# A change to a kernel

A Trainium2 kernel in Tile for eight cores. Each change is traced through the code before it is run; then its result is given, and at the end why.

## The inputs

From the reference program:

~~~python
kernel_name = 'mk_adaln_d1_jaxref_r4_eddf33'
~~~

The reference program's inputs, by name, type and shape, before any split over the cores:

~~~text
L0_attn_x: bfloat16 [16, 1024, 256]
L0_attn_q_w: bfloat16 [256, 256]
L0_attn_q_b: bfloat16 [256]
L0_attn_k_w: bfloat16 [256, 256]
L0_attn_k_b: bfloat16 [256]
L0_attn_v_w: bfloat16 [256, 256]
L0_attn_v_b: bfloat16 [256]
L0_attn_o_w: bfloat16 [256, 256]
L0_attn_o_b: bfloat16 [256]
L0_ffn_w_gate: bfloat16 [704, 256]
L0_ffn_w_up: bfloat16 [704, 256]
L0_ffn_w_down: bfloat16 [256, 704]
L0_c: bfloat16 [16, 256]
L0_wmod: bfloat16 [256, 1536]
~~~

## The kernel

This version passes the check below. Lines that stand in the diff are not repeated here, as marked.

~~~python
import numpy as np
import concourse.bass as bass
import concourse.tile as tile
from concourse import mybir
from contextlib import ExitStack
F32 = mybir.dt.float32
BF = mybir.dt.bfloat16
F16 = mybir.dt.float16
I32 = mybir.dt.int32
I16 = mybir.dt.int16
ACT = mybir.ActivationFunctionType
OP = mybir.AluOpType
X = mybir.AxisListType.X
D, H, HD, S, I = 256, 16, 16, 1024, 704
CR = 63
def input_shard_spec():
    ax = ("core_a", "core_b", "hbm")
    return {
        "L0_attn_x": (ax, None, None),
        "L0_c": (ax, None),
        "L0_ffn_w_gate": (ax, None),
        "L0_ffn_w_up": (ax, None),
        "L0_ffn_w_down": (ax, None),
    }
def _consts(nc):
    slopes = np.array([(2.0 ** -0.5) * (2.0 ** -0.5) ** i for i in range(H)], np.float32)
    pos = np.arange(S, dtype=np.float32)
    ali = slopes[:, None] * pos[None, :]
    hi = ali.astype(np.float16)
    lo = (ali - hi.astype(np.float32)).astype(np.float16)
    kaug = np.zeros((2, 2, 16, 8, 512), np.float16)
    qaug = np.zeros((2, 16, 8, 512), np.float16)
    for h in range(H):
        for c in range(2):
            kaug[c, h % 2, 0, h // 2] = hi[h, 512 * c:512 * c + 512]
            kaug[c, h % 2, 1, h // 2] = lo[h, 512 * c:512 * c + 512]
            kaug[c, h % 2, 15, h // 2] = 1.0
        qaug[h % 2, 0, h // 2] = 1.0
        qaug[h % 2, 1, h // 2] = 1.0
    p = np.arange(64)[:, None]
    f = np.arange(128)[None, :]
    B = -60000.0
    msk = np.stack([np.where(f > p, B, 0.0), np.where(f > p + 64, B, 0.0),
                    np.where(p > f, B, 0.0), np.where(p + 64 > f, B, 0.0)], 1)
    msk = np.concatenate([msk, msk], 0).astype(np.float16)
    i64 = np.concatenate([np.eye(64), np.eye(64)], 0).astype(np.float16)
    c = {}
    c["kaug"] = nc.inline_tensor(kaug, name="c_kaug")
    c["qaug"] = nc.inline_tensor(qaug, name="c_qaug")
    c["msk"] = nc.inline_tensor(msk, name="c_msk")
    c["i64"] = nc.inline_tensor(i64, name="c_i64")
    c["id32"] = nc.inline_tensor(np.eye(128, dtype=np.float32), name="c_id32")
    c["id16"] = nc.inline_tensor(np.eye(128, dtype=np.float16), name="c_id16")
    c["nid16"] = nc.inline_tensor((-np.eye(128)).astype(np.float16), name="c_nid16")
    return c
def kernel(tc, ins, outs):
    nc = tc.nc
    V, G, A, PE, SP = nc.vector, nc.gpsimd, nc.scalar, nc.tensor, nc.sync
    consts = _consts(nc)
    x_in, c_in = ins["L0_attn_x"], ins["L0_c"]
    out = outs[0]
    with ExitStack() as es:
# ... lines 63 to 72 stand in the diff
        SP.dma_start(cs[:], c_in[:, :])
        xs = []
        for b in range(2):
            xt = cp.tile([128, 8, D], BF, name=f"xt{b}")
            xs.append(xt)
        def load_x(b, q):
            SP.dma_start(xs[b][:, 4 * q:4 * q + 4, :], x_in[b, 512 * q:512 * q + 512, :].rearrange("(t p) f -> p t f", p=128))
        load_x(0, 0)
        wm = cp.tile([128, 2, 6 * D], BF, name="wm")
        A.dma_start(wm[:], ins["L0_wmod"].rearrange("(k p) f -> p k f", p=128))
        id32 = cp.tile([128, 128], F32, name="id32")
        id16 = cp.tile([128, 128], F16, name="id16")
        nid16 = cp.tile([128, 128], F16, name="nid16")
        msk = cp.tile([128, 4, 128], F16, name="msk")
        i64 = cp.tile([128, 64], F16, name="i64")
        A.dma_start(id32[:], consts["id32"][:, :])
        SP.dma_start(id16[:], consts["id16"][:, :])
        wns = {}
        for nm in ("k", "q", "v", "o"):
            wn = wp.tile([128, 2, D], BF, name="wn", bufs=3)
            (A if nm in "qk" else SP).dma_start(wn[:], ins[f"L0_attn_{nm}_w"].rearrange("(k p) f -> p k f", p=128))
            wns[nm] = wn
        bcol = cp.tile([128, 3, 2], BF, name="bcol")
        for i, nm in enumerate(("q", "k", "v")):
            SP.dma_start(bcol[:, i, :], ins[f"L0_attn_{nm}_b"].rearrange("(k p) -> p k", p=128))
        SP.dma_start(nid16[:], consts["nid16"][:, :])
        SP.dma_start(msk[:], consts["msk"][:, :, :])
        SP.dma_start(i64[:], consts["i64"][:, :])
        idb = cp.tile([128, 128], BF, name="idb")
        V.tensor_copy(idb[:], id16[:])
        zero = cp.tile([128, 136], F16, name="zero")
        V.memset(zero[:], 0.0)
        QA, KA, VA = {}, {}, {}
        def alloc_attn(b, c):
            qa = bp.tile([128, 8, 512], F16, name="QA", bufs=2)
            ka = bp.tile([128, 8, 512], F16, name="KA", bufs=3)
            va = bp.tile([128, 4, H, HD + 1], F16, name="VA", bufs=4)
            for j in range(2):
                SP.dma_start(qa[64 * j + 48:64 * j + 64, :, :], consts["qaug"][j, :, :, :])
                SP.dma_start(ka[64 * j + 48:64 * j + 64, :, :], consts["kaug"][c, j, :, :, :])
            G.memset(va[:, :, :, HD:HD + 1], 1.0)
            QA[b, c], KA[b, c], VA[b, c] = qa, ka, va
        ct = cp.tile([2, D], F32, name="ct")
        A.activation(ct[:], cs[:], ACT.Tanh, scale=0.5)
        V.scalar_tensor_tensor(ct[:], ct[:], 1.0, cs[:], op0=OP.add, op1=OP.mult)
        c2 = ct
        V.tensor_scalar(c2[:], ct[:], 128.0, None, op0=OP.mult)
        sT = cp.tile([128, 2, 2], F32, name="sT")
        p0 = ps([128, 2, 2])
        for k in range(2):
            PE.transpose(p0[:, k, :], c2[:, 128 * k:128 * k + 128], id32[0:2, 0:2])
        V.tensor_copy(sT[:], p0[:])
        sH = cp.tile([128, 2, 2], F16, name="sH")
        sL = cp.tile([128, 2, 2], F16, name="sL")
        V.tensor_copy(sH[:], sT[:])
        V.tensor_sub(sL[:], sT[:], sH[:])
        modT = cp.tile([128, 4, 2], F32, name="modT")
        for m in range(4):
            p0 = ps([128, 2])
            n = 0
            for k in range(2):
                for s_ in (sH, sL):
                    PE.matmul(p0[:], lhsT=wm[:, k, 128 * m:128 * m + 128], rhs=s_[:, k, :], start=n == 0, stop=n == 3)
                    n += 1
            V.tensor_scalar(modT[:, m, :], p0[:], 1.0 / 256, 1.0 if m >= 2 else 0.0, op0=OP.mult, op1=OP.add)
        ones = cp.tile([128, 128], F16, name="ones")
        V.memset(ones[:], 1.0)
        wT = {}
        def load_wT(nm):
            t = cp.tile([128, 2, D], BF, name=f"w{nm}T")
            p0 = ps([128, 2, D], BF)
            for k in range(2):
                for m in range(2):
                    PE.transpose(p0[:, k, 128 * m:128 * m + 128], wns[nm][:, m, 128 * k:128 * k + 128], idb[:])
            if nm == "q":
                A.activation(t[:], p0[:], ACT.Copy, scale=0.25)
            else:
                A.activation(t[:], p0[:], ACT.Copy)
            wT[nm] = t
        for nm in ("k", "q", "v"):
            load_wT(nm)
# ... lines 154 to 166 stand in the diff
            nb = wp.tile([128, 4], F32, name="lnb")
            V.tensor_scalar(v[:, :nt], mv[:, :nt, 1], 1e-5, None, op0=OP.add)
            V.tensor_scalar(y[:, :nt].bitcast(I32), v[:, :nt].bitcast(I32), 1, None, op0=OP.logical_shift_right)
            V.tensor_scalar(y[:, :nt].bitcast(I32), y[:, :nt].bitcast(I32), -1.0, float(0x5F3759DF), op0=OP.mult, op1=OP.add)
            for _ in range(3):
                V.tensor_tensor(a[:, :nt], y[:, :nt], y[:, :nt], op=OP.mult)
                V.scalar_tensor_tensor(a[:, :nt], a[:, :nt], -0.5, v[:, :nt], op0=OP.mult, op1=OP.mult)
# ... lines 174 to 222 stand in the diff
            mx = wp.tile([128, 2, 2, 4, W], F32, name=f"mx{c}")
            for g2 in range(2):
                g = 2 * gg + g2
                for t in range(4):
                    for cc in range(W):
# ... lines 228 to 234 stand in the diff
                            if last:
                                for u in range(2):
                                    PE.matmul(p0[:, nk - 128 + 64 * u:nk - 64 + 64 * u], lhsT=msk[o:o + 64, 2 + u, :], rhs=i64[o:o + 64, :],
                                              start=False, stop=u == 1, tile_position=(o, 0), skip_group_check=True)
                            V.tensor_reduce(mx[:, j, g2, t, cc:cc + 1], p0[:, :nk], axis=X, op=OP.max)
            m16 = wp.tile([128, 16], F16, name="m16")
            if c == 0:
                V.tensor_copy(m16[:], mx[:].rearrange("p j g t w -> p (j g t w)"))
            else:
                V.tensor_tensor(m16[:].rearrange("p (j g t) -> p j g t", j=2, g=2), mx[:, :, :, :, 0], mx[:, :, :, :, 1], op=OP.max)
            pT = ps([16, 128])
            PE.matmul(pT[:], lhsT=m16[:], rhs=nid16[:], start=True, stop=True)
            mT = wp.tile([16, 128], F16, name="mT")
# ... lines 248 to 326 stand in the diff
            wmine = cp.tile([128, NW], F16, name="wmine")
            G.memset(wmine[:], 0.0)
            for i, nm in enumerate(("gate", "up")):
# ... lines 330 to 356 stand in the diff
            sLB = cp.tile([128, 2, 2, 128], F16, name="sLB")
            sH32 = cp.tile([128, 2, 2], F32, name="sH32")
            sL32 = cp.tile([128, 2, 2], F32, name="sL32")
            G.tensor_copy(sH32[:], sH[:])
            G.tensor_copy(sL32[:], sL[:])
            for k in range(2):
                for b in range(2):
                    G.tensor_scalar(sHB[:, k, b, :], ones[:], sH32[:, k, b:b + 1], None, op0=OP.mult)
# ... lines 365 to 376 stand in the diff
                    elif nm == "cb":
                        A.activation(t[:], p0[:], ACT.Copy, scale=1.0 / 256, bias=1.0)
                    else:
                        sg = wp.tile([128, D], F32, name="sg", bufs=1)
                        mg = wp.tile([128, D], F32, name="mg", bufs=1)
                        A.activation(t[:], p0[:], ACT.Copy, scale=1.0 / 256)
                        V.tensor_scalar(sg[:], t[:], 0.0, 2.0, op0=OP.is_ge, op1=OP.mult)
                        V.scalar_tensor_tensor(mg[:], t[:], -1.0, t[:], op0=OP.mult, op1=OP.max)
# ... lines 385 to 391 stand in the diff
            V.memset(one1[:], 1.0)
# ... lines 393 to 398 stand in the diff
                PE.matmul(pbo[:], lhsT=bvB[:, k, :], rhs=wT["o"][:, k, :], start=False, stop=k == 1)
            for b in range(2):
# ... lines 401 to 406 stand in the diff
                for k in range(2):
                    w32 = wp.tile([128, D], F32, name="w32", bufs=1)
                    G.tensor_tensor(w32[:], wT["o"][:, k, :], rowmod["ga", b][:], op=OP.mult)
# ... lines 410 to 505 stand in the diff
~~~

## The check

Each version is built for the chip and then run in the instruction-level simulator with its race detector on. The run must end, and the outputs must be finite and agree with the reference within bounds. A version can fail by a data race, a semaphore race, a deadlock, NaN or inf, wrong values, a read of memory that it has not written, or a refusal by the build. The simulator fills memory that was never written with NaN and refuses most reads of bytes that still belong to an earlier tile. Tile gives a tile its slot at its first write; tiles of one tag take their slots in the order in which the code first writes them, while other ready work may be reordered; a deadlock over slots is found when the kernel is built.

## Change 1, to the kernel above

~~~diff
--- before.py
+++ after.py
@@ -63,10 +63,11 @@
         cp = es.enter_context(tc.sbuf_pool(name="const", bufs=1))
         bp = es.enter_context(tc.sbuf_pool(name="batch", bufs=2))
         wp = es.enter_context(tc.sbuf_pool(name="work", bufs=2))
-        pp = es.enter_context(tc.sbuf_pool(name="pexp", bufs=5))
-        stp = es.enter_context(tc.psum_pool(name="st", bufs=2))
+        pp = es.enter_context(tc.sbuf_pool(name="pexp", bufs=10))
+        stp = es.enter_context(tc.psum_pool(name="st", bufs=3))
         op = es.enter_context(tc.psum_pool(name="acc", bufs=1))
-        mp = es.enter_context(tc.psum_pool(name="misc", bufs=3))
+        xp = es.enter_context(tc.psum_pool(name="mxp", bufs=2))
+        mp = es.enter_context(tc.psum_pool(name="misc", bufs=2))
         def ps(shape, dt=F32):
             return mp.tile(shape, dt, name="mps", tag="mps")
         cs = cp.tile([2, D], BF, name="cs")
@@ -154,13 +155,12 @@
         bc32 = cp.tile([128, 3, 2], F32, name="bc32")
         V.tensor_copy(bc32[:], bcol[:])
         V.tensor_scalar(bc32[:, 0, :], bcol[:, 0, :], 0.25, None, op0=OP.mult)
-        def ln_stats(tiles):
-            nt = len(tiles)
-            mv = wp.tile([128, 4, 2], F32, name="mv")
-            for i, t in enumerate(tiles):
+        def ln_acc(mv, tiles, a, e):
+            for i in range(a, e):
                 st6 = wp.tile([128, 6], F32, name="st6", bufs=4)
-                V.bn_stats(st6[:], t)
+                V.bn_stats(st6[:], tiles[i])
                 V.bn_aggr(mv[:, i, :], st6[:])
+        def ln_fin(mv, nt):
             v = wp.tile([128, 4], F32, name="lnv")
             y = wp.tile([128, 4], F32, name="lny")
             a = wp.tile([128, 4], F32, name="lna")
@@ -174,49 +174,114 @@
                 V.scalar_tensor_tensor(y[:, :nt], a[:, :nt], 1.5, y[:, :nt], op0=OP.add, op1=OP.mult)
             V.scalar_tensor_tensor(nb[:, :nt], mv[:, :nt, 0], -1.0, y[:, :nt], op0=OP.mult, op1=OP.mult)
             return y, nb
-        def stage_qkv(b, hf):
-            alloc_attn(b, hf)
+        qk_ready = set()
+        used = [0, 0]
+        def acq(k=0):
+            while used[k] >= 2:
+                yield
+            used[k] += 1
+        def rel(k=0):
+            used[k] -= 1
+        def qkv(b, hf):
             sc = nc.dram_tensor(f"sc{b}{hf}", [2, 2, 256, 512], F16)
-            r, nb = ln_stats([xs[b][:, 4 * hf + t, :] for t in range(4)])
+            tl = [xs[b][:, 4 * hf + t, :] for t in range(4)]
+            mv = wp.tile([128, 4, 2], F32, name="mv", bufs=4)
+            ln_acc(mv, tl, 0, 2)
+            yield
+            ln_acc(mv, tl, 2, 4)
+            yield
+            r, nb = ln_fin(mv, 4)
             hH = bp.tile([128, 2, 512], F16, name="hH")
             hL = bp.tile([128, 2, 512], F16, name="hL")
-            n = wp.tile([128, 4, D], F32, name="h2")
+            n = wp.tile([128, 4, D], F32, name="h2", bufs=1)
             for t in range(4):
-                G.tensor_scalar(n[:, t, :], xs[b][:, 4 * hf + t, :], r[:, t:t + 1], nb[:, t:t + 1], op0=OP.mult, op1=OP.add)
+                G.tensor_scalar(n[:, t, :], tl[t], r[:, t:t + 1], nb[:, t:t + 1], op0=OP.mult, op1=OP.add)
+            yield
+            yield
             for k in range(2):
+                yield from acq()
                 p0 = ps([128, 512])
                 for t in range(4):
                     PE.transpose(p0[:, 128 * t:128 * t + 128], n[:, t, 128 * k:128 * k + 128], id32[:])
+                yield
                 h32 = wp.tile([128, 512], F32, name="h32")
                 A.activation(h32[:], p0[:], ACT.Identity, bias=modT[:, k, b:b + 1], scale=modT[:, 2 + k, b:b + 1])
+                rel()
                 V.tensor_copy(hH[:, k, :], h32[:])
                 G.tensor_sub(hL[:, k, :], h32[:], hH[:, k, :])
+                yield
+            alloc_attn(b, hf)
             for nm, dst, i in (("k", KA[b, hf], 1), ("q", QA[b, hf], 0)):
                 for m in range(2):
                     hi = wp.tile([128, 512], F16, name="hi", bufs=3)
                     lo = wp.tile([128, 512], F16, name="lo", bufs=3)
+                    yield from acq()
                     p0 = ps([128, 512])
                     nn = 0
-                    for k in range(2):
-                        for s_ in (hH, hL):
+                    for s_ in (hH, hL):
+                        for k in range(2):
                             PE.matmul(p0[:], lhsT=wT[nm][:, k, 128 * m:128 * m + 128], rhs=s_[:, k, :], start=nn == 0, stop=nn == 3)
                             nn += 1
+                    yield
                     bias = bc32[:, i, m:m + 1]
                     A.activation(hi[:], p0[:], ACT.Identity, bias=bias)
                     V.scalar_tensor_tensor(lo[:], p0[:], bias, hi[:], op0=OP.add, op1=OP.subtract)
+                    rel()
                     SP.dma_start(sc[i, 0, 128 * m:128 * m + 128, :], hi[:])
                     SP.dma_start(sc[i, 1, 128 * m:128 * m + 128, :], lo[:])
+                    yield
                 for s_, w in enumerate((0, 1, 0) if nm == "k" else (0, 0, 1)):
                     for j in range(2):
                         SP.dma_start(dst[64 * j + 16 * s_:64 * j + 16 * s_ + 16, :, :],
                                      sc[i, w, :, :].rearrange("(g j d) c -> j d g c", j=2, d=16)[j])
             for t2 in range(2):
+                yield from acq()
                 p0 = ps([128, 2, D])
                 for t in range(2):
                     for k in range(2):
                         o = 128 * (2 * t2 + t)
                         PE.matmul(p0[:, t, :], lhsT=hH[:, k, o:o + 128], rhs=wT["v"][:, k, :], start=k == 0, stop=k == 1)
+                yield
                 A.activation(VA[b, hf][:, 2 * t2:2 * t2 + 2, :, 0:HD], p0[:].rearrange("p t (h d) -> p t h d", d=HD), ACT.Copy)
+                rel()
+                yield
+            qk_ready.add((b, hf))
+        def max_ops(b, c, g):
+            qa = QA[b, c]
+            W = c + 1
+            mx = wp.tile([128, 2, 4, W], F32, name=f"mx{c}", bufs=4)
+            out_ = []
+            def op(t, cc):
+                nk = 512 if cc < c else 128 * (t + 1)
+                last = cc == c
+                pj = [xp.tile([128, 512], F32, name="xps") for j in range(2)]
+                for j in range(2):
+                    o = 64 * j
+                    PE.matmul(pj[j][:, :nk], lhsT=qa[o:o + CR, g, 128 * t:128 * t + 128], rhs=KA[b, cc][o:o + CR, g, 0:nk],
+                              start=True, stop=not last, tile_position=(o, 0), skip_group_check=True)
+                if last:
+                    for u in range(2):
+                        for j in range(2):
+                            o = 64 * j
+                            PE.matmul(pj[j][:, nk - 128 + 64 * u:nk - 64 + 64 * u], lhsT=msk[o:o + 64, 2 + u, :], rhs=i64[o:o + 64, :],
+                                      start=False, stop=u == 1, tile_position=(o, 0), skip_group_check=True)
+                for j in range(2):
+                    V.tensor_reduce(mx[:, j, t, cc:cc + 1], pj[j][:, :nk], axis=X, op=OP.max)
+            def fin0():
+                m16 = wp.tile([128, 8], F16, name="m16")
+                if W == 1:
+                    V.tensor_copy(m16[:], mx[:].rearrange("p j t w -> p (j t w)"))
+                else:
+                    V.tensor_tensor(m16[:].rearrange("p (j t) -> p j t", j=2), mx[:, :, :, 0], mx[:, :, :, 1], op=OP.max)
+                return m16
+            def fin1(m16):
+                pT = xp.tile([8, 128], F32, name="xps")
+                PE.matmul(pT[:], lhsT=m16[:], rhs=nid16[:], start=True, stop=True)
+                mT = wp.tile([8, 128], F16, name="mT")
+                V.tensor_copy(mT[:], pT[:])
+                for j in range(2):
+                    SP.dma_start(qa[64 * j + CR:64 * j + CR + 1, g, :], mT[4 * j:4 * j + 4, :])
+            return [(op, t, cc) for t in range(4) for cc in range(W)], fin0, fin1
         def stage_max(b, c, gg):
             qa = QA[b, c]
             W = c + 1
@@ -228,7 +293,7 @@
                         nk = 512 if cc < c else 128 * (t + 1)
                         for j in range(2):
                             o = 64 * j
-                            p0 = ps([128, 512])
+                            p0 = xp.tile([128, 512], F32, name="xps")
                             last = cc == c
                             PE.matmul(p0[:, :nk], lhsT=qa[o:o + CR, g, 128 * t:128 * t + 128], rhs=KA[b, cc][o:o + CR, g, 0:nk],
                                       start=True, stop=not last, tile_position=(o, 0), skip_group_check=True)
@@ -248,79 +313,88 @@
             V.tensor_copy(mT[:], pT[:])
             for j in range(2):
                 SP.dma_start(qa[64 * j + CR:64 * j + CR + 1, 2 * gg:2 * gg + 2, :], mT[8 * j:8 * j + 8, :])
-        def stage_attn(b, c, g, Ab):
+        Os, Ps, Abs = {}, {}, {}
+        def qk_exp(b, c, g, kt):
             qa = QA[b, c]
-            O = op.tile([128, 4, 2, HD + 1], F32, name="O")
-            PE.matmul(O[:].rearrange("p a b c -> p (a b c)"), lhsT=zero[:, 0:128], rhs=zero[:, 0:136], start=True, stop=False, skip_group_check=True)
-            for kt in range(4 * c + 4):
-                q0 = max(0, 128 * kt - 512 * c)
-                n = 512 - q0
-                ka = KA[b, kt // 4]
-                kc = 128 * (kt % 4)
-                st = stp.tile([128, 2, 512], F32, name="sps")
-                for j in range(2):
-                    o = 64 * j
-                    PE.matmul(st[:, j, :n], lhsT=ka[o:o + 64, g, kc:kc + 128], rhs=qa[o:o + 64, g, q0:512],
-                              start=True, stop=kt < 4 * c, tile_position=(o, 0), skip_group_check=True)
-                if kt >= 4 * c:
-                    for u in range(2):
-                        for j in range(2):
-                            o = 64 * j
-                            PE.matmul(st[:, j, 64 * u:64 * u + 64], lhsT=msk[o:o + 64, u, :], rhs=i64[o:o + 64, :], start=False,
-                                      stop=u == 1, tile_position=(o, 0), skip_group_check=True)
-                P = pp.tile([128, 2, 512], BF, name="P")
-                A.activation(P[:, :, :n], st[:, :, :n], ACT.Exp)
-                for j in range(2):
-                    for qt in range(q0 // 128, 4):
-                        off = 128 * qt - q0
-                        PE.matmul(O[:, qt, j, :], lhsT=P[:, j, off:off + 128], rhs=VA[b, kt // 4][:, kt % 4, 2 * g + j, :],
-                                  start=False, stop=kt == 4 * c + qt, skip_group_check=True)
-            R = wp.tile([128, 4, 2], F32, name="R")
-            V.reciprocal(R[:], O[:, :, :, HD])
-            V.tensor_tensor(Ab[:, :, 32 * g:32 * g + 32].rearrange("p t (j d) -> p t j d", j=2), O[:, :, :, 0:HD],
-                            R[:].unsqueeze(3).broadcast_to([128, 4, 2, HD]), op=OP.mult)
-        Abs = {}
-        def attention(b, c):
-            Ab = bp.tile([128, 4, D], F16, name="Ab")
-            Abs[b, c] = Ab
-            stage_max(b, c, 0)
-            for gg in range(4):
-                if gg < 3:
-                    stage_max(b, c, gg + 1)
-                for g2 in range(2):
-                    stage_attn(b, c, 2 * gg + g2, Ab)
+            q0 = max(0, 128 * kt - 512 * c)
+            n = 512 - q0
+            ka = KA[b, kt // 4]
+            kc = 128 * (kt % 4)
+            sts = [stp.tile([128, 512], F32, name="sps") for j in range(2)]
+            for j in range(2):
+                o = 64 * j
+                PE.matmul(sts[j][:, :n], lhsT=ka[o:o + 64, g, kc:kc + 128], rhs=qa[o:o + 64, g, q0:512],
+                          start=True, stop=kt < 4 * c, tile_position=(o, 0), skip_group_check=True)
+            if kt >= 4 * c:
+                for u in range(2):
+                    for j in range(2):
+                        o = 64 * j
+                        PE.matmul(sts[j][:, 64 * u:64 * u + 64], lhsT=msk[o:o + 64, u, :], rhs=i64[o:o + 64, :], start=False,
+                                  stop=u == 1, tile_position=(o, 0), skip_group_check=True)
+            pj = []
+            for j in range(2):
+                P = pp.tile([128, 512], BF, name="P")
+                A.activation(P[:, :n], sts[j][:, :n], ACT.Exp)
+                pj.append(P)
+            Ps[b, c, g, kt] = pj
+        def pv(b, c, g, kt):
+            q0 = max(0, 128 * kt - 512 * c)
+            if kt == 0:
+                O = op.tile([128, 4, 2, HD + 1], F32, name="O")
+                Os[b, c, g] = O
+                PE.matmul(O[:].rearrange("p a b c -> p (a b c)"), lhsT=zero[:, 0:128], rhs=zero[:, 0:136], start=True, stop=False, skip_group_check=True)
+            O = Os[b, c, g]
+            pj = Ps.pop((b, c, g, kt))
+            for j in range(2):
+                for qt in range(q0 // 128, 4):
+                    off = 128 * qt - q0
+                    PE.matmul(O[:, qt, j, :], lhsT=pj[j][:, off:off + 128], rhs=VA[b, kt // 4][:, kt % 4, 2 * g + j, :],
+                              start=False, stop=kt == 4 * c + qt, skip_group_check=True)
+            if kt == 4 * c + 3:
+                Ab = Abs[b, c]
+                R = wp.tile([128, 4, 2], F32, name="R")
+                V.reciprocal(R[:], O[:, :, :, HD])
+                V.tensor_tensor(Ab[:, :, 32 * g:32 * g + 32].rearrange("p t (j d) -> p t j d", j=2), O[:, :, :, 0:HD],
+                                R[:].unsqueeze(3).broadcast_to([128, 4, 2, HD]), op=OP.mult)
         C22 = float(2 ** 22)
         def quant32(src, dst, P, nb):
-            mx = wp.tile([128, 64], F32, name="qmx")
-            rs = wp.tile([128, 64], F32, name="qrs")
+            mx = wp.tile([128, 44], F32, name="qmx", bufs=3)
+            rs = wp.tile([128, 44], F32, name="qrs", bufs=3)
             V.tensor_reduce(mx[:P, :nb], src, axis=X, op=OP.max, apply_absolute_value=True)
             V.tensor_scalar(mx[:P, :nb], mx[:P, :nb], 1.0 / 6.0, 1e-12, op0=OP.mult, op1=OP.max)
             V.reciprocal(rs[:P, :nb], mx[:P, :nb])
             V.tensor_scalar(rs[:P, :nb], rs[:P, :nb], 1.0 - 2.0 ** -22, None, op0=OP.mult)
-            y = wp.tile([128, 64, 16], F32, name="qy", bufs=1)
-            m = wp.tile([128, 64, 16], F32, name="qm", bufs=1)
-            q = wp.tile([128, 64, 16], F16, name="qq", bufs=1)
+            y = wp.tile([128, 44, 16], F32, name="qy")
+            m = wp.tile([128, 44, 16], F32, name="qm")
+            q = wp.tile([128, 44, 16], F16, name="qq")
             G.tensor_tensor(y[:P, :nb], src, rs[:P, :nb].unsqueeze(2).broadcast_to([P, nb, 16]), op=OP.mult)
+            yield
+            yield
             V.tensor_scalar(m[:P, :nb].bitcast(I32), y[:P, :nb].bitcast(I32), 0x7F800000, None, op0=OP.bitwise_and)
             V.tensor_scalar(m[:P, :nb], m[:P, :nb], 1.0, 1.5 * C22, op0=OP.max, op1=OP.mult)
             V.tensor_tensor(y[:P, :nb], y[:P, :nb], m[:P, :nb], op=OP.add)
             V.tensor_tensor(q[:P, :nb], y[:P, :nb], m[:P, :nb], op=OP.subtract)
             G.tensor_tensor(dst, q[:P, :nb], mx[:P, :nb].unsqueeze(2).broadcast_to([P, nb, 16]), op=OP.mult)
+            yield
+            yield
         def quant16(src, dst, nb):
-            mx = wp.tile([128, 48], F32, name="hmx")
-            rs = wp.tile([128, 48], F32, name="hrs")
-            ms = wp.tile([128, 48], F32, name="hms")
+            mx = wp.tile([128, 44], F32, name="hmx", bufs=3)
+            rs = wp.tile([128, 44], F32, name="hrs", bufs=3)
             V.tensor_reduce(mx[:, :nb], src, axis=X, op=OP.max, apply_absolute_value=True)
             V.tensor_scalar(mx[:, :nb], mx[:, :nb], 1.0 / 6.0, 1e-12, op0=OP.mult, op1=OP.max)
             V.reciprocal(rs[:, :nb], mx[:, :nb])
-            y = wp.tile([128, 44, 16], F16, name="hy")
+            y = wp.tile([128, 44, 16], F16, name="hy", bufs=3)
             m = wp.tile([128, 44, 16], F16, name="hm")
             G.tensor_tensor(y[:, :nb], src, rs[:, :nb].unsqueeze(2).broadcast_to([128, nb, 16]), op=OP.mult)
+            yield
+            yield
             V.tensor_scalar(m[:, :nb].bitcast(I16), y[:, :nb].bitcast(I16), 0x7C00, None, op0=OP.bitwise_and)
             V.tensor_scalar(m[:, :nb], m[:, :nb], 1.0, 768.0, op0=OP.max, op1=OP.mult)
             V.tensor_tensor(y[:, :nb], y[:, :nb], m[:, :nb], op=OP.add)
             V.tensor_tensor(y[:, :nb], y[:, :nb], m[:, :nb], op=OP.subtract)
             G.tensor_tensor(dst, y[:, :nb], mx[:, :nb].unsqueeze(2).broadcast_to([128, nb, 16]), op=OP.mult)
+            yield
+            yield
         NW = 2 * 88 * 2 + 6 * 32
         wall = cp.tile([128, 8, NW], F16, name="wall")
         def ffn_weights():
@@ -330,27 +404,43 @@
                 wn = wp.tile([88, D], BF, name="fwn")
                 SP.dma_start(wn[:], ins[f"L0_ffn_w_{nm}"][:, :])
                 wq = wp.tile([88, D], F16, name="fwq")
-                quant32(wn[:].rearrange("p (a e) -> p a e", e=16), wq[:].rearrange("p (a e) -> p a e", e=16), 88, 16)
+                yield from quant32(wn[:].rearrange("p (a e) -> p a e", e=16), wq[:].rearrange("p (a e) -> p a e", e=16), 88, 16)
+                yield from acq()
                 p0 = ps([128, 2, 88], F16)
                 for k in range(2):
                     PE.transpose(p0[:, k, :], wq[:, 128 * k:128 * k + 128], id16[:88, :88])
+                yield
                 V.tensor_copy(wmine[:, 176 * i:176 * i + 176], p0[:].rearrange("p k n -> p (k n)"))
+                rel()
+                yield
             wn = wp.tile([32, I], BF, name="fwn2", bufs=1)
             SP.dma_start(wn[:], ins["L0_ffn_w_down"][:, :])
             wq = wp.tile([32, I], F16, name="fwq2", bufs=1)
-            quant32(wn[:].rearrange("p (a e) -> p a e", e=16), wq[:].rearrange("p (a e) -> p a e", e=16), 32, 44)
+            yield from quant32(wn[:].rearrange("p (a e) -> p a e", e=16), wq[:].rearrange("p (a e) -> p a e", e=16), 32, 44)
+            yield from acq()
             p0 = ps([128, 6, 32], F16)
             for k in range(6):
                 P = 128 if k < 5 else 64
                 PE.transpose(p0[:P, k, :], wq[:, 128 * k:128 * k + P], id16[:32, :32])
+            yield
             V.tensor_copy(wmine[:, 352:352 + 160], p0[:, 0:5, :].rearrange("p k n -> p (k n)"))
             V.tensor_copy(wmine[:64, 512:544], p0[:64, 5, :])
-            with tc.collective(replica_groups=[list(range(8))], shared_outs=[wall[:]], sems=1) as cc:
-                (recv,) = cc.sems
-                cc.remote_dma_broadcast_einops(wall[:], wmine[:], remote_sem=recv, repeat="R p f -> S p R f")
-                cc.wait_inc(recv, 16, acquire=[wall[:]])
-        def w_gu(i, k, c):
-            return wall[:, 4 * c:4 * c + 4, 176 * i + 88 * k:176 * i + 88 * k + 88]
+            rel()
+            yield
+            stack = ExitStack()
+            cc = stack.enter_context(tc.collective(replica_groups=[list(range(8))], shared_outs=[wall[:]], sems=1))
+            (recv,) = cc.sems
+            yield
+            cc.remote_dma_broadcast_einops(wall[:], wmine[:], remote_sem=recv, repeat="R p f -> S p R f")
+            for _ in range(12):
+                yield
+            cc.wait_inc(recv, 16, acquire=[wall[:]])
+            stack.close()
+            wall_ok[0] = True
+            yield
+        wall_ok = [False]
+        def w_gu(i, k, q):
+            return wall[:, 2 * q:2 * q + 2, 176 * i + 88 * k:176 * i + 88 * k + 88]
         rowmod, woG, boG = {}, [], []
         def rowmods():
             sHB = cp.tile([128, 2, 2, 128], F16, name="sHB")
@@ -365,12 +455,14 @@
                     G.tensor_scalar(sLB[:, k, b, :], ones[:], sL32[:, k, b:b + 1], None, op0=OP.mult)
             for b in range(2):
                 for sec, nm in ((2, "ga"), (3, "sb"), (4, "cb"), (5, "gb")):
+                    yield from acq()
                     p0 = ps([128, D])
                     n = 0
                     for k in range(2):
                         for s_ in (sHB, sLB):
                             PE.matmul(p0[:], lhsT=s_[:, k, b, :], rhs=wm[:, k, D * sec:D * sec + D], start=n == 0, stop=n == 3)
                             n += 1
+                    yield
                     t = cp.tile([128, D], F32, name=f"{nm}{b}")
                     if nm == "sb":
                         A.activation(t[:], p0[:], ACT.Copy, scale=1.0 / 256)
@@ -385,7 +477,11 @@
                         V.tensor_scalar(mg[:], mg[:], 0.25, None, op0=OP.max)
                         V.scalar_tensor_tensor(t[:], sg[:], -1.0, mg[:], op0=OP.add, op1=OP.mult)
                     rowmod[nm, b] = t
+                    rel()
+                    yield
+            yield from acq()
             load_wT("o")
+            rel()
             obr = cp.tile([1, D], BF, name="obr")
             SP.dma_start(obr[:], ins["L0_attn_o_b"][:].unsqueeze(0))
             one1 = cp.tile([1, 128], BF, name="one1")
@@ -393,6 +489,7 @@
             bvB = cp.tile([128, 2, 128], BF, name="bvB")
             for k in range(2):
                 G.tensor_scalar(bvB[:, k, :], ones[:], bc32[:, 2, k:k + 1], None, op0=OP.mult)
+            yield from acq()
             pbo = ps([128, D])
             PE.matmul(pbo[:], lhsT=one1[:], rhs=obr[:], start=True, stop=False)
             for k in range(2):
@@ -401,6 +498,8 @@
                 t = cp.tile([128, D], F32, name=f"boG{b}")
                 V.tensor_tensor(t[:], pbo[:], rowmod["ga", b][:], op=OP.mult)
                 boG.append(t)
+            rel()
+            yield
             for b in range(2):
                 hi = cp.tile([128, 2, D], F16, name=f"woH{b}")
                 lo = cp.tile([128, 2, D], F16, name=f"woL{b}")
@@ -410,96 +509,220 @@
                     V.tensor_copy(hi[:, k, :], w32[:])
                     G.tensor_sub(lo[:, k, :], w32[:], hi[:, k, :])
                 woG.append((hi, lo))
-        def bc4(t, n):
+                yield
+        def bcn(t, n):
             return t[:].unsqueeze(1).broadcast_to([128, n, D])
-        def stage_ffn(b, c, splits):
+        def ffn(b, c, t0, n, pa=None, bk=0):
+            pa = pa or ps
             Ab = Abs[b, c]
-            x1 = bp.tile([128, 4, D], F32, name="x1")
-            G.tensor_tensor(x1[:], xs[b][:, 4 * c:4 * c + 4, :], bc4(boG[b], 4), op=OP.add)
-            aT = bp.tile([128, 4, 2, 128], F16, name="aT")
-            pT = ps([128, 4, 2, 128], F16)
-            for t in range(4):
+            x1 = bp.tile([128, 2, D], F32, name="x1", bufs=4)
+            G.tensor_tensor(x1[:, :n, :], xs[b][:, 4 * c + t0:4 * c + t0 + n, :], bcn(boG[b], n), op=OP.add)
+            yield from acq(bk)
+            pT = pa([128, 2, 2, 128], F16)
+            for t in range(n):
                 for k in range(2):
-                    PE.transpose(pT[:, t, k, :], Ab[:, t, 128 * k:128 * k + 128], id16[:])
-            A.activation(aT[:], pT[:], ACT.Copy)
-            for t2 in range(2):
-                p0 = ps([128, 2, D])
-                for t in range(2):
-                    n = 0
-                    for k in range(2):
-                        for w in woG[b]:
-                            PE.matmul(p0[:, t, :], lhsT=aT[:, 2 * t2 + t, k, :], rhs=w[:, k, :], start=n == 0, stop=n == 3)
-                            n += 1
-                V.tensor_tensor(x1[:, 2 * t2:2 * t2 + 2, :], p0[:], x1[:, 2 * t2:2 * t2 + 2, :], op=OP.add)
-            r, nb = ln_stats([x1[:, t, :] for t in range(4)])
-            h2 = wp.tile([128, 4, D], F32, name="h2")
-            for t in range(4):
+                    PE.transpose(pT[:, t, k, :], Ab[:, t0 + t, 128 * k:128 * k + 128], id16[:])
+            yield
+            aT = bp.tile([128, 2, 2, 128], F16, name="aT")
+            A.activation(aT[:, :n], pT[:, :n], ACT.Copy)
+            rel(bk)
+            yield
+            yield from acq(bk)
+            p0 = pa([128, 2, D])
+            for t in range(n):
+                i = 0
+                for k in range(2):
+                    for w in woG[b]:
+                        PE.matmul(p0[:, t, :], lhsT=aT[:, t, k, :], rhs=w[:, k, :], start=i == 0, stop=i == 3)
+                        i += 1
+            yield
+            V.tensor_tensor(x1[:, :n, :], p0[:, :n, :], x1[:, :n, :], op=OP.add)
+            rel(bk)
+            mv = wp.tile([128, 4, 2], F32, name="mv", bufs=4)
+            ln_acc(mv, [x1[:, t, :] for t in range(n)], 0, n)
+            yield
+            r, nb = ln_fin(mv, n)
+            h2 = wp.tile([128, 2, D], F32, name="hx", bufs=3)
+            for t in range(n):
                 G.tensor_scalar(h2[:, t, :], x1[:, t, :], r[:, t:t + 1], nb[:, t:t + 1], op0=OP.mult, op1=OP.add)
-            G.tensor_tensor(h2[:], h2[:], bc4(rowmod["cb", b], 4), op=OP.mult)
-            G.tensor_tensor(h2[:], h2[:], bc4(rowmod["sb", b], 4), op=OP.add)
-            xq = wp.tile([128, 4, D], F16, name="xq")
-            quant32(h2[:].rearrange("p t (a e) -> p (t a) e", e=16), xq[:].rearrange("p t (a e) -> p (t a) e", e=16), 128, 64)
-            pT = ps([128, 4, 2, 128], F16)
-            for t in range(4):
+            G.tensor_tensor(h2[:, :n], h2[:, :n], bcn(rowmod["cb", b], n), op=OP.mult)
+            G.tensor_tensor(h2[:, :n], h2[:, :n], bcn(rowmod["sb", b], n), op=OP.add)
+            yield
+            yield
+            yield
+            xq = wp.tile([128, 2, D], F16, name="xq")
+            yield from quant32(h2[:, :n].rearrange("p t (a e) -> p (t a) e", e=16), xq[:, :n].rearrange("p t (a e) -> p (t a) e", e=16), 128, 16 * n)
+            yield from acq(bk)
+            pT = pa([128, 2, 2, 128], F16)
+            for t in range(n):
                 for k in range(2):
                     PE.transpose(pT[:, t, k, :], xq[:, t, 128 * k:128 * k + 128], id16[:])
-            xT = bp.tile([128, 4, 2, 128], F16, name="xT")
-            A.activation(xT[:], pT[:], ACT.Copy)
-            t0 = 0
-            for ns in splits:
-                ym = bp.tile([128, ns, D], BF, name="ym")
-                for tt in range(ns):
-                    t = t0 + tt
-                    hh = wp.tile([128, I], F16, name="hh")
-                    for cc in range(2):
-                        sl = slice(352 * cc, 352 * cc + 352)
-                        pg, pu = ps([128, 352]), ps([128, 352])
-                        for i, p_ in enumerate((pg, pu)):
-                            for k in range(2):
-                                PE.matmul(p_[:].rearrange("p (r n) -> p r n", r=4), lhsT=xT[:, t, k, :], rhs=w_gu(i, k, cc), start=k == 0, stop=k == 1)
-                        th = wp.tile([128, 352], F32, name="th")
-                        A.activation(th[:], pg[:], ACT.Tanh, scale=0.5)
-                        V.scalar_tensor_tensor(th[:], th[:], 1.0, pg[:], op0=OP.add, op1=OP.mult)
-                        V.tensor_tensor(hh[:, sl], th[:], pu[:], op=OP.mult)
-                    hq = wp.tile([128, I], F16, name="hq")
-                    quant16(hh[:].rearrange("p (a e) -> p a e", e=16), hq[:].rearrange("p (a e) -> p a e", e=16), 44)
-                    pT2 = ps([128, 6, 128], F16)
-                    for k in range(6):
-                        P = 128 if k < 5 else 64
-                        PE.transpose(pT2[:P, k, :], hq[:, 128 * k:128 * k + P], id16[:])
-                    hT = wp.tile([128, 6, 128], F16, name="hT")
-                    A.activation(hT[:, 0:5, :], pT2[:, 0:5, :], ACT.Copy)
-                    V.tensor_copy(hT[:64, 5, :], pT2[:64, 5, :])
-                    p0 = ps([128, D])
-                    for k in range(6):
-                        P = 128 if k < 5 else 64
-                        PE.matmul(p0[:].rearrange("p (r n) -> p r n", r=8), lhsT=hT[:P, k, :], rhs=wall[:P, :, 352 + 32 * k:384 + 32 * k], start=k == 0, stop=k == 5)
-                    y0 = wp.tile([128, D], F32, name="y0")
-                    V.scalar_tensor_tensor(y0[:], p0[:], 0.5, rowmod["gb", b][:], op0=OP.mult, op1=OP.mult)
-                    G.tensor_tensor(ym[:, tt, :], y0[:], x1[:, t, :], op=OP.add)
+            yield
+            xT = bp.tile([128, 2, 2, 128], F16, name="xT")
+            A.activation(xT[:, :n], pT[:, :n], ACT.Copy)
+            rel(bk)
+            yield
+            ym = bp.tile([128, 2, D], BF, name="ym", bufs=4)
+            yms[b, c, t0] = ym
+            hhs = {}
+            def gu(t):
+                hh = wp.tile([128, I], F16, name="hh", bufs=4)
+                hhs[t] = hh
+                for q in range(4):
+                    yield from acq(bk)
+                    pg = pa([128, 2, 176])
+                    for i in range(2):
+                        for k in range(2):
+                            PE.matmul(pg[:, i, :].rearrange("p (r n) -> p r n", r=2), lhsT=xT[:, t, k, :], rhs=w_gu(i, k, q), start=k == 0, stop=k == 1)
+                    yield
+                    th = wp.tile([128, 176], F32, name="th")
+                    A.activation(th[:], pg[:, 0, :], ACT.Tanh, scale=0.5)
+                    V.scalar_tensor_tensor(th[:], th[:], 1.0, pg[:, 0, :], op0=OP.add, op1=OP.mult)
+                    V.tensor_tensor(hh[:, 176 * q:176 * q + 176], th[:], pg[:, 1, :], op=OP.mult)
+                    rel(bk)
+                    yield
+            def rest(t):
+                hq = wp.tile([128, I], F16, name="hq")
+                yield from quant16(hhs[t][:].rearrange("p (a e) -> p a e", e=16), hq[:].rearrange("p (a e) -> p a e", e=16), 44)
+                yield from acq(bk)
+                pT2 = pa([128, 6, 128], F16)
+                for k in range(6):
+                    P = 128 if k < 5 else 64
+                    PE.transpose(pT2[:P, k, :], hq[:, 128 * k:128 * k + P], id16[:])
+                yield
+                hT = wp.tile([128, 6, 128], F16, name="hT")
+                A.activation(hT[:, 0:5, :], pT2[:, 0:5, :], ACT.Copy)
+                V.tensor_copy(hT[:64, 5, :], pT2[:64, 5, :])
+                rel(bk)
+                yield
+                yield from acq(bk)
+                p0 = pa([128, D])
+                for k in range(6):
+                    P = 128 if k < 5 else 64
+                    PE.matmul(p0[:].rearrange("p (r n) -> p r n", r=8), lhsT=hT[:P, k, :], rhs=wall[:P, :, 352 + 32 * k:384 + 32 * k], start=k == 0, stop=k == 5)
+                yield
+                y0 = wp.tile([128, D], F32, name="y0")
+                V.scalar_tensor_tensor(y0[:], p0[:], 0.5, rowmod["gb", b][:], op0=OP.mult, op1=OP.mult)
+                rel(bk)
+                G.tensor_tensor(ym[:, t, :], y0[:], x1[:, t, :], op=OP.add)
+            yield from gu(0)
+            if n == 1:
+                yield from rest(0)
+            else:
+                a, e = gu(1), rest(0)
+                while a or e:
+                    if a and next(a, 1):
+                        a = None
+                    if e and next(e, 1):
+                        e = None
+                    yield
+                yield from rest(1)
+            ready.append((b, c, t0, n))
+        yms, ready = {}, []
+        def gathers():
+            while True:
+                if not ready:
+                    yield
+                    continue
+                b, c, t0, ns = ready.pop(0)
+                ym = yms[b, c, t0]
                 every = nc.dram_tensor(f"ev{b}{c}{t0}", [8, 128, ns * D], BF)
-                with tc.collective(replica_groups=[list(range(8))], shared_outs=[every[:, :, :]], sems=1) as cc:
-                    (recv,) = cc.sems
-                    cc.remote_dma_broadcast_einops(every[:, :, :], ym[:].rearrange("p t f -> p (t f)"), remote_sem=recv, repeat="R p f -> S R p f")
-                    cc.wait_inc(recv, 16, acquire=[every[:, :, :]])
+                stack = ExitStack()
+                cc = stack.enter_context(tc.collective(replica_groups=[list(range(8))], shared_outs=[every[:, :, :]], sems=1))
+                (recv,) = cc.sems
+                yield
+                cc.remote_dma_broadcast_einops(every[:, :, :], ym[:, :ns, :].rearrange("p t f -> p (t f)"), remote_sem=recv, repeat="R p f -> S R p f")
+                for _ in range(10 if not tail[0] else 0):
+                    yield
+                cc.wait_inc(recv, 16, acquire=[every[:, :, :]])
+                stack.close()
                 r0 = 512 * c + 128 * t0
                 for r in range(8):
                     SP.dma_start(out[2 * r + b, r0:r0 + 128 * ns, :].rearrange("(t p) f -> p t f", p=128), every[r, :, :].rearrange("p (t f) -> p t f", f=D))
-                t0 += ns
-        stage_qkv(0, 0)
+                yield
+        tail = [False]
+        def run(*gens):
+            for g_ in gens:
+                yield from g_
+        def waitfor(cond):
+            while not cond():
+                yield
+        def lazy(f, *a):
+            yield from f(*a)
+        steps = [(b, c, g, kt) for b in range(2) for c in range(2) for g in range(8) for kt in range(4 * c + 4)]
+        first = {}
+        for i, (b, c, g, kt) in enumerate(steps):
+            if kt == 0:
+                first[b, c, g] = i
+        LAT = 5
         load_x(0, 1)
-        attention(0, 0)
-        stage_qkv(0, 1)
+        for _ in qkv(0, 0):
+            pass
         load_x(1, 0)
         load_x(1, 1)
-        ffn_weights()
-        attention(0, 1)
-        rowmods()
-        stage_qkv(1, 0)
-        stage_qkv(1, 1)
-        attention(1, 0)
-        stage_ffn(0, 0, (4,))
-        attention(1, 1)
-        stage_ffn(0, 1, (4,))
-        stage_ffn(1, 0, (4,))
-        stage_ffn(1, 1, (2, 2))
+        done_chunks = set()
+        att = lambda b, c: (lambda: (b, c) in done_chunks)
+        streams = [
+            run(qkv(0, 1), waitfor(lambda: len(woG) == 2 and wall_ok[0]), waitfor(att(0, 0)), lazy(ffn, 0, 0, 0, 2), waitfor(att(0, 1)), lazy(qkv, 1, 1),
+                lazy(ffn, 0, 1, 0, 2), waitfor(att(1, 0)), lazy(ffn, 1, 0, 0, 2)),
+            run(rowmods(), ffn_weights(), waitfor(att(0, 0)), lazy(qkv, 1, 0), lazy(ffn, 0, 0, 2, 2), waitfor(att(0, 1)),
+                lazy(ffn, 0, 1, 2, 2), waitfor(att(1, 0)), lazy(ffn, 1, 0, 2, 2)),
+            gathers(),
+        ]
+        maxq = []
+        groups = [(b, c, g) for b in range(2) for c in range(2) for g in range(8)]
+        gi = [0]
+        pend1 = []
+        def pull_group():
+            b, c, g = groups[gi[0]]
+            gi[0] += 1
+            ops, fin0, fin1 = max_ops(b, c, g)
+            ln, S0 = 4 * c + 4, first[b, c, g]
+            for k, o in enumerate(ops):
+                maxq.append([S0 - LAT - ln + (k + 1) * ln / len(ops), o, (fin0, fin1) if k == len(ops) - 1 else None])
+        def do_max(i):
+            while pend1:
+                f, m16 = pend1.pop(0)
+                f(m16)
+            while True:
+                if not maxq:
+                    if gi[0] == len(groups) or groups[gi[0]][:2] not in QA or groups[gi[0]][:2] not in qk_ready:
+                        return
+                    pull_group()
+                if maxq[0][0] > i:
+                    return
+                _, (f, t, cc), fin = maxq.pop(0)
+                f(t, cc)
+                if fin:
+                    pend1.append((fin[1], fin[0]()))
+        with tc.manual_schedule(engines={mybir.EngineType.PE, mybir.EngineType.Activation, mybir.EngineType.DVE, mybir.EngineType.Pool}):
+            do_max(-1)
+            do_max(-1)
+            prev = None
+            for i, st_ in enumerate(steps):
+                b, c, g, kt = st_
+                if g == 0 and kt == 0:
+                    Abs[b, c] = bp.tile([128, 4, D], F16, name="Ab")
+                qk_exp(*st_)
+                do_max(i)
+                if prev:
+                    pv(*prev)
+                    if prev[2:] == (7, 4 * prev[1] + 3):
+                        done_chunks.add(prev[:2])
+                prev = st_
+                for g_ in streams if i % 2 else (streams[1], streams[0], streams[2]):
+                    next(g_, None)
+            pv(*prev)
+            done_chunks.add((1, 1))
+            tail[0] = True
+            def pax(shape, dt=F32):
+                return xp.tile(shape, dt, name="xps")
+            ts = [ffn(1, 1, 0, 2), ffn(1, 1, 2, 2, pax, 1)]
+            live = streams[:2] + ts
+            for k in range(400):
+                live = [g_ for g_ in live if next(g_, 1) is None]
+                next(streams[2])
+                if not live and not ready:
+                    break
+            for k in range(3):
+                next(streams[2])
~~~

### Trace

1. Hunks in order.
 - Pools: `pexp` 5 to 10, `st` 2 to 3, new PSUM pool `mxp` with 2, `misc` 3 to 2.
 - `ln_stats` is split into `ln_acc` and `ln_fin`.
 - `stage_qkv` becomes generator `qkv` with `acq`/`rel`; `alloc_attn` moves later; `h2` gets bufs=1.
 - `max_ops` handles one head pair; `stage_max` takes `xps` but has no caller left.
 - `stage_attn` splits into `qk_exp` and `pv`, one bank per `j`.
 - `quant32`, `quant16`, `ffn_weights` and `rowmods` become generators, the first two with new bufs.
 - `ffn` works on two row tiles; gate/up goes in quarters of 176 columns.
 - `gathers` holds a collective open across yields; the driver runs 192 steps under `manual_schedule`, then a tail.

2. PSUM. `sps` is [128,512] F32, one bank, times 3; `O` 1; `xps` 2; `mps` 2: eight banks. The largest misc tiles are [128,2,256] F32 (2048 B) and [128,6,128] F16 (1536 B), each within a bank.

3. SBUF in bytes per partition, padded to 32.
 - const: xt 8192, wm 6144, wall 8704, rowmods 8192, four wT 4096, woG 4096, boG 2048, sHB/sLB 2048, wmine 1088, the rest 6048: 50656.
 - batch: QA 16384, KA 24576, VA 8704, hH/hL 8192, Ab 4096, x1 8192, aT and xT 4096, ym 4096: 78336.
 - work: qy/qm/qq 14080, hy/hm 7040, hh 5632, hx 6144, hi/lo 6144, h2 4096, h32 4096, hT 3072, wn 3072, hq 2816, fwn2/fwq2 2816, sg/mg/w32 3072, and 11392 small: 73472.
 - pexp: 10 × 1024 = 10240.

 The sum is 212704. The Trainium skill's SBUF page leaves about 208 KiB after the descriptor scratch. It fits by about 100 bytes, provided nothing else takes space.

4. Row tiles. Do two TensorE row tiles meet in one bank? In `qk_exp`, `sts[j]` is a separate tile per `j`, and the mask matmuls for row `o = 64*j` go to the same `sts[j]`. `max_ops` does likewise with `pj[j]`. The skill's PSUM page calls different row tiles in one bank a collision; separate tiles close that.

5. Accumulation. The score matmul has `start=True` over columns `:n`; masks with `start=False` hit columns 0 to 127, inside `n` (at least 128). In `pg`, i=0 finishes both k before the i=1 start clears the bits of the bank, so nothing is lost. `O` is started by the zero matmul at kt==0. Contents agree with the earlier code.

6. `sps` slots with three bufs. Step 0 takes s0, s1; step 1 takes s2, then s0 after the j=0 Exp of step 0, already issued on ScalarE. A middle and the last step repeat this. `P` has ten slots, two per step, read one step later. `O` (one slot) is reused only after `reciprocal` and `tensor_tensor` of the previous group, issued in its last `pv`.

7. Misc slots. Does a third tile wait for a read that is issued only later? Every `ps` in the loop follows `acq()`, which stops at two, and `rel()` follows the reading instruction. Out-of-order release can occur, but slots come from a free pool. The holder needs no new slot to reach its reader.

8. Are `QA` row 63 and the other rows there before `qk_exp`? Step ranges: (0,0) 0–31, (0,1) 32–95, (1,0) 96–127, (1,1) 128–191. `do_max(-1)` runs groups 0 and 1; deadlines -8..-5 and -4..-1. The second call issues their `fin1`; two pending `m16` fit two slots.
 - `qkv(0,1)`: 2 yields for statistics, 2, 4, 8, 4, totalling 20; ready at i=20. Group (0,1,0) has deadlines 20–27, `fin1` at 28, before 32.
 - Stream 1: `rowmods` 19 yields, weights 18, collective 1+12+1, totalling 51; `qkv(1,0)` starts near i=51 and is ready near 71. Its first deadlines are 88–91.
 - Stream 0: `ffn(0,0,0,2)` begins at i=50 when `wall_ok` is set, takes about 37 yields, then waits for att(0,1), done at i=96; `qkv(1,1)` is ready near 116–120. Deadlines 116–123, first use 128.

 Delays from `acq` are short, since holders release at their next turn. The margins hold.

9. Rotating attention tiles. KA(1,1) reuses KA(0,0), last read at step 91; `waitfor(att(0,1))` opens at 96. QA(1,0), allocated near 59, follows the last QA(0,0) read at 31. Ab(1,1) is first written in `pv` at i=136 and needs both transposes of Ab(0,1): `ffn(0,1,2,2)` starts near 112 and `ffn(0,1,0,2)` near 117. About 19 steps remain.

10. Work tiles live across yields. `r`, `nb` are consumed with no yield between. `h2` (one slot): the three `qkv` runs in the loop span about 0–20, 51–71, 96–117, never overlapping. `hh`: two per ffn, two streams, four slots. `xT`: two ffn, two slots. In the tail the two `ts` reach `xT` near k=13, while stream 0's last gate/up matmul falls near step 180; x1 then counts at most four. `hh` of `ts` reaches four only near k=21, after stream 0 ends near step 190.

11. `fin1`: m16 columns are j*4+t, so mT rows 4j..4j+3 are 512 negated maxima in query order. The move is 4×128 into 1×512, as 8×128 went into 1×2×512 earlier. `def op` is local to `max_ops`, so `op.tile` in `pv` still names the pool.

12. Collectives. Could two be open together? `gathers` pops only after an ffn ends, which follows `wall_ok`, set after the weights collective closes; gathers are serial. `wait_inc` with `acquire` precedes every read of `every`. `wall` is read only by ffn, started after `wall_ok` in stream 0, and after `ffn_weights()` in stream 1. How the collective treats other instructions issued while it is open is not shown by the printed lines.

13. Tail. If both `ts` end together, `ready` holds two; the first is popped, the next turn sends and stores it, the next pops the second and the loop breaks; three more `next` calls send and store it. No chunk is lost.

14. Gate/up quarters: `wall[:, 2q:2q+2, ...]` gives 2×88 = 176 columns to `hh[:, 176*q:...]`, four quarters for 704. The quantization arithmetic is unchanged.

15. Weighing. No certain fault appears. The riskiest places are the narrow space margin and slot cycles under the fixed engine order; the riskiest new access is the `qk_exp` read of `QA` row 63, closed by `S0 - LAT - ln` with `qk_ready`. A pass is forecast; a deadlock at build would be the next most likely outcome.

Verdict before the run: it passes the check (chance of passing: 77 in 100).

### Result

The version passed the check.

## Why change 1 passed

A near version deadlocked:

~~~text
concourse.bass_interp.DeadlockException: Deadlock detected!
Tile mv_7669 (needed by I-7672, InstBNStatsAggregate from kernel.py::162) is waiting for a slot of tag 'mv' (without tag= or offset=, a tile's tag is its name) of pool 'work' (bufs=2); all of that tag's slots are held by mv_7659, mv_7664.
If the tiles on a line above must be live at the same time, raise bufs= for their tag or give some of them another tag.
Core 0, ins I-7673, InstTensorTensor from kernel.py::539 deadlocked waiting for instruction I-7672, InstBNStatsAggregate from kernel.py::162 to start in instruction I-7673
[cut]
~~~

From that version to this one:

~~~diff
--- before.py
+++ after.py
@@ -186,5 +186,5 @@
             sc = nc.dram_tensor(f"sc{b}{hf}", [2, 2, 256, 512], F16)
             tl = [xs[b][:, 4 * hf + t, :] for t in range(4)]
-            mv = wp.tile([128, 4, 2], F32, name="mv")
+            mv = wp.tile([128, 4, 2], F32, name="mv", bufs=4)
             ln_acc(mv, tl, 0, 2)
             yield
@@ -539,5 +539,5 @@
             V.tensor_tensor(x1[:, :n, :], p0[:, :n, :], x1[:, :n, :], op=OP.add)
             rel(bk)
-            mv = wp.tile([128, 4, 2], F32, name="mv")
+            mv = wp.tile([128, 4, 2], F32, name="mv", bufs=4)
             ln_acc(mv, [x1[:, t, :] for t in range(n)], 0, n)
             yield
@@ -718,5 +718,5 @@
             def pax(shape, dt=F32):
                 return xp.tile(shape, dt, name="xps")
-            ts = [ffn(1, 1, 0, 1), ffn(1, 1, 1, 1, pax, 1), ffn(1, 1, 2, 1), ffn(1, 1, 3, 1, pax, 1)]
+            ts = [ffn(1, 1, 0, 2), ffn(1, 1, 2, 2, pax, 1)]
             live = streams[:2] + ts
             for k in range(400):
~~~

The place most likely to break was tag `mv`. In `ffn`, `ln_acc` writes it, a `yield` follows, and only then does `ln_fin` read it for the last time, so every generator that reaches that point in the same turn holds one slot.

The near version's tail ran four one-tile `ffn` generators on two `mv` slots. Its message fits one turn: each emits `V.tensor_tensor`, the `mv` and `st6` tiles, `bn_stats` and `bn_aggr`, five ids, matching mv_7659, mv_7664, mv_7669. I-7673, the stuck InstTensorTensor, comes from line 539, the `V.tensor_tensor` that heads the second hunk, and is then likely the fourth generator's first instruction of that turn. The reads that would free the first two slots stand in `ln_fin` calls issued one turn later, behind I-7672 on VectorE, whose order `tc.manual_schedule` keeps as written.

Here `ts` holds two generators and both `mv` lines say `bufs=4`. Streams 0 and 1 add at most one live `mv` each, so four slots cover all holders. Which of the two edits would suffice alone is not run; with both old streams past their statistics, two holders would also fit two slots.

The deciding rule comes from the message: tiles live at the same time under one tag need that many slots. The near deadlock was found in the build, so it produced no program for a chip.

The trace in hindsight. Steps 6, 7 and 10 decided it by testing tile lifetimes against the fixed order, but step 10 covered `r` and `nb` and passed over `mv`, which does live across a `yield`; the main risk was therefore named only in kind, in step 15's "slot cycles under the fixed engine order".

Recounts agree: 20 `qkv` yields, 37 for a two-tile `ffn`, 51 for stream 1 before `qkv(1, 0)`, 192 steps, and 212704 bytes with about 100 spare. The result settles the space doubt and the slot doubt for this build. Step 12 left the collective's treatment of other instructions unseen; the pass shows the checker accepts it, not what a chip does.

To carry over. When straight-line stages become interleaved generators under a manual schedule, count for each tag how many tiles all the generators together can hold between first write and last read in one turn, tail included, and compare that with `bufs`.
